# A change to a kernel

A Trainium2 kernel in raw Bass. Each change is traced through the code before it is run; then its result is given, and at the end why.

## The inputs

From the reference program:

~~~python
kernel_name = 'mk_dlrm_tower_d1_rec_r8_85b26d'
~~~

The reference program's inputs, by name, type and shape:

~~~text
dense_ctx: float32 [2048, 16]
ids: int32 [2048, 32]
tbl_0: float32 [1250, 256]
tbl_1: float32 [1250, 256]
tbl_2: float32 [12500, 256]
tbl_3: float32 [12500, 256]
tbl_4: float32 [1000, 256]
tbl_5: float32 [1250, 256]
tbl_6: float32 [12500, 256]
tbl_7: float32 [1000, 256]
tbl_8: float32 [1000, 256]
tbl_9: float32 [12500, 256]
tbl_10: float32 [1250, 256]
tbl_11: float32 [1250, 256]
tbl_12: float32 [1250, 256]
tbl_13: float32 [1000, 256]
tbl_14: float32 [1250, 256]
tbl_15: float32 [1250, 256]
tbl_16: float32 [1000, 256]
tbl_17: float32 [1250, 256]
tbl_18: float32 [1000, 256]
tbl_19: float32 [1250, 256]
tbl_20: float32 [1250, 256]
tbl_21: float32 [12500, 256]
tbl_22: float32 [1250, 256]
tbl_23: float32 [12500, 256]
tbl_24: float32 [1250, 256]
tbl_25: float32 [12500, 256]
tbl_26: float32 [1250, 256]
tbl_27: float32 [12500, 256]
tbl_28: float32 [1250, 256]
tbl_29: float32 [1000, 256]
tbl_30: float32 [1000, 256]
tbl_31: float32 [1000, 256]
W_top1: float32 [512, 512]
b_top1: float32 [512]
W_top2: float32 [512, 256]
b_top2: float32 [256]
W_top3: float32 [256, 1]
~~~

## The kernel

This version passes the check below.

~~~python
from contextlib import ExitStack
import concourse.bass as bass
from concourse import mybir
F32 = mybir.dt.float32
F32R = mybir.dt.float32r
I32 = mybir.dt.int32
U32 = mybir.dt.uint32
ALU = mybir.AluOpType
ACT = mybir.ActivationFunctionType
P = 128
N_FIELDS = 32
QUAD = P // N_FIELDS
PICKS = 4
FPU = 4
SPG = P // FPU
BLOCK = 64
GROUP = 256
def dlrm_tower(nc, index_t, base_t, pick_ids, pick_tables, dense_t, table, w1_t, b1_t, w2, b2_t, w3_t, out):
    D = table.shape[1]
    ND = dense_t.shape[1]
    H1, H2 = w2.shape
    HALVES = D // P
    UNITS = (N_FIELDS - PICKS) // FPU
    SUBS = BLOCK // SPG
    GATHERS = UNITS * SUBS
    BLOCKS = index_t.shape[1] // GATHERS
    FQ, TQ = BLOCK // QUAD, P // QUAD
    TILES = BLOCKS // 2
    BPG = GROUP // BLOCK
    JOBS = pick_ids.shape[0]
    M1C, M2C = H1 // P, H2 // P
    KC = N_FIELDS // QUAD
    V = pick_tables[0].shape[0]
    VC = 8
    VP = V // VC
    ROWS, COLS = 8, 3
    PIECES = VC * D // 512
    assert HALVES == 2 and ND <= N_FIELDS and VP * VC == V and VP <= P and JOBS == PICKS * BLOCKS // BPG
    with ExitStack() as ctx:
        def sb(name, shape, dt=F32):
            return ctx.enter_context(nc.sbuf_tensor(name, shape, dt))
        def pb(name, shape):
            return ctx.enter_context(nc.psum_tensor(name, shape, F32))
        def sem(name):
            return ctx.enter_context(nc.semaphore(name))
        raw = sb("raw", [P, BLOCKS, GATHERS], U32)
        base = sb("base", [P, GATHERS], U32)
        index = sb("index", [P, BLOCKS, GATHERS], U32)
        rows = [sb(f"rows{r}", [P, SUBS, D]) for r in range(ROWS)]
        cols = [sb(f"cols{r}", [P, HALVES, BLOCK, N_FIELDS]) for r in range(COLS)]
        stage = [sb(f"stage{g}", [P, HALVES, GROUP, PICKS]) for g in range(2)]
        pairs = [sb(f"pairs{p}", [P, KC, P]) for p in range(2)]
        hidden1 = sb("hidden1", [P, M1C, P])
        hidden2 = sb("hidden2", [P, M2C, P])
        score = sb("score", [1, 2, P])
        w1_sb = sb("w1_sb", [P, KC, H1])
        w2_sb = sb("w2_sb", [P, M1C, H2])
        w3_sb = sb("w3_sb", [P, M2C])
        b1_sb = sb("b1_sb", [P, M1C])
        b2_sb = sb("b2_sb", [P, M2C])
        identity = sb("identity", [P, P])
        minus_identity = sb("minus_identity", [P, P], F32R)
        row_number = sb("row_number", [VP, VC])
        pick_id = sb("pick_id", [JOBS, GROUP], I32)
        pick_id_f = sb("pick_id_f", [JOBS, GROUP])
        one_hot = [sb(f"one_hot{k}", [VP, VC, GROUP], F32R) for k in range(2)]
        table_raw = [flat[0:VP, :].rearrange("p (c d) -> p c d", c=VC) for flat in
                     [stage[g][:, :, :, :].rearrange("p h s j -> p (h s j)") for g in range(2)] +
                     [cols[COLS - 1][:, h, :, :].rearrange("p s f -> p (s f)") for h in range(HALVES)]]
        table_hi = sb("table_hi", [VP, PICKS, VC, D], F32R)
        table_lo = sb("table_lo", [VP, PICKS, VC, D], F32R)
        ps_turn = [pb(f"ps_turn{k}", [P, HALVES, BLOCK, FPU]) for k in range(2)]
        ps_gram = [pb(f"ps_gram{k}", [P, FQ, N_FIELDS]) for k in range(2)]
        ps_l1 = pb("ps_l1", [P, M1C, P])
        ps_l23 = pb("ps_l23", [P, 512])
        ps_pick = pb("ps_pick", [P, HALVES, GROUP])
        ps_ids = pb("ps_ids", [P, 512])
        ps_low = [ps_l1[0:VP, :, :].rearrange("p m b -> p (m b)"), ps_l23[0:VP, :]]
        index_loaded = [sem(f"index_loaded{i}") for i in range(2)]
        index_ready = sem("index_ready")
        gathered = [sem(f"gathered{r}") for r in range(ROWS)]
        transposed, cols_ready = sem("transposed"), sem("cols_ready")
        gram_done, pairs_ready = sem("gram_done"), sem("pairs_ready")
        pairs_zeroed = sem("pairs_zeroed")
        dense_loaded = [sem(f"dense_loaded{p}") for p in range(2)]
        identity_zeroed, identity_ready, minus_ready = sem("identity_zeroed"), sem("identity_ready"), sem("minus_ready")
        numbers_ready = sem("numbers_ready")
        w1_loaded, w_loaded = sem("w1_loaded"), sem("w_loaded")
        ids_loaded, ids_ready, ids_spread = sem("ids_loaded"), sem("ids_ready"), sem("ids_spread")
        table_loaded = [sem(f"table_loaded{j}") for j in range(PICKS)]
        hi_ready, low_done, lo_ready = sem("hi_ready"), sem("low_done"), sem("lo_ready")
        one_hot_ready, picked = sem("one_hot_ready"), sem("picked")
        stage_ready, picks_placed = sem("stage_ready"), sem("picks_placed")
        l1_done, hidden1_ready = sem("l1_done"), sem("hidden1_ready")
        l2_done, hidden2_ready = sem("l2_done"), sem("hidden2_ready")
        l3_done, score_ready = sem("l3_done"), sem("score_ready")
        stored = [sem(f"stored{p}") for p in range(2)]
        block = ctx.enter_context(nc.Block())
        @block.sync
        def _(sp):
            sp.dma_start(base[:, :], base_t).then_inc(index_loaded[0], 16)
            index_v = index_t.rearrange("p (t g) -> p t g", t=BLOCKS)
            sp.dma_start(raw[:, 0:1, :], index_v[:, 0:1, :]).then_inc(index_loaded[0], 16)
            sp.dma_start(raw[:, 1:BLOCKS, :], index_v[:, 1:BLOCKS, :]).then_inc(index_loaded[1], 16)
            sp.dma_start(pick_id[:, :], pick_ids).then_inc(ids_loaded, 16)
            def load_table(j):
                sp.dma_start(table_raw[j], pick_tables[j].rearrange("(p c) d -> p c d", c=VC)
                             ).then_inc(table_loaded[j], 16)
            def load_dense(n):
                sp.dma_start(pairs[n % 2][0:ND, 0, :], dense_t[n]).then_inc(dense_loaded[n % 2], 16)
            for j in range(PICKS):
                load_table(j)
            sp.wait_ge(pairs_zeroed, 2)
            load_dense(0)
            load_dense(1)
            sp.dma_start(w1_sb[:, :, :], w1_t).then_inc(w1_loaded, 16)
            sp.dma_start(b1_sb[:, :], b1_t).then_inc(w_loaded, 16)
            sp.dma_start(b2_sb[:, :], b2_t).then_inc(w_loaded, 16)
            sp.dma_start(w3_sb[:, :], w3_t).then_inc(w_loaded, 16)
            sp.dma_start(w2_sb[:, :, :], w2.rearrange("(m p) n -> p m n", p=P)).then_inc(w_loaded, 16)
            for n in range(TILES):
                if n + 2 < TILES:
                    sp.wait_ge(l1_done, n + 1)
                    load_dense(n + 2)
                sp.wait_ge(score_ready, n + 1)
                sp.dma_start(out[n:n + 1, :], score[:, n % 2, :]).then_inc(stored[n % 2], 16)
            for p in range(2):
                sp.wait_ge(stored[p], 16 * (TILES // 2))
        @block.gpsimd
        def _(pool):
            pool.memset(identity[:, :], 0.0).then_inc(identity_zeroed, 1)
            pool.iota(row_number[:, :], [[1, VC]], base=0, channel_multiplier=VC,
                      allow_small_or_imprecise_dtypes=True).then_inc(numbers_ready, 1)
            pool.wait_ge(identity_zeroed, 1)
            pool.affine_select(out=identity[:, :], in_=identity[:, :], compare_op=ALU.not_equal, fill=1.0,
                               base=0, pattern=[[-1, P]], channel_multiplier=1).then_inc(identity_ready, 1)
            pool.wait_ge(index_ready, 1)
            for t in range(BLOCKS):
                if t == 1:
                    pool.wait_ge(index_ready, 2)
                for u in range(UNITS):
                    x = UNITS * t + u
                    if x >= ROWS:
                        pool.wait_ge(transposed, x - ROWS + 1)
                    for k in range(SUBS):
                        pool.indirect_dma_start(
                            out=rows[x % ROWS][:, k, :], out_offset=None, in_=table,
                            in_offset=bass.IndirectOffsetOnAxis(ap=index[:, t, SUBS * u + k:SUBS * u + k + 1], axis=0),
                        ).then_inc(gathered[x % ROWS], 16)
        @block.tensor
        def _(pe):
            def transposes(x):
                pe.wait_ge(gathered[x % ROWS], 16 * SUBS * (x // ROWS + 1))
                if x >= 2:
                    pe.wait_ge(cols_ready, x - 1)
                for h in range(HALVES):
                    for k in range(SUBS):
                        last = pe.transpose(ps_turn[x % 2][:, h, SPG * k:SPG * (k + 1), :],
                                            rows[x % ROWS][:, k, h * P:(h + 1) * P], identity[:, :])
                last.then_inc(transposed, 1)
            def split_table(j):
                pe.wait_ge(hi_ready, j + 1)
                raw_v = table_raw[j].rearrange("p c d -> p (c d)")
                hi_v = table_hi[:, j, :, :].rearrange("p c d -> p (c d)")
                for i in range(PIECES):
                    x = PIECES * j + i
                    if x >= 2:
                        pe.wait_ge(lo_ready, x - 1)
                    pe.matmul(ps_low[x % 2], identity[0:VP, 0:VP], raw_v[:, 512 * i:512 * (i + 1)],
                              start=True, stop=False)
                    pe.matmul(ps_low[x % 2], minus_identity[0:VP, 0:VP], hi_v[:, 512 * i:512 * (i + 1)],
                              start=False, stop=True).then_inc(low_done, 1)
            def spread_ids(q):
                pe.matmul(ps_ids[0:VP, 0:GROUP], identity[0:JOBS, q:q + 1].broadcast_to([JOBS, VP]), pick_id_f[:, :],
                          start=True, stop=True).then_inc(ids_spread, 1)
            def pick(q, h):
                j = q % PICKS
                if h == 0:
                    pe.wait_ge(one_hot_ready, q + 1)
                    if q + 1 < JOBS:
                        spread_ids(q + 1)
                    if q < PICKS:
                        pe.wait_ge(lo_ready, PIECES * (j + 1))
                    if q >= 1:
                        pe.wait_ge(stage_ready, q)
                for c in range(VC):
                    pe.matmul(ps_pick[:, h, :], table_hi[:, j, c, h * P:(h + 1) * P], one_hot[q % 2][:, c, :],
                              start=(c == 0), stop=False)
                    last = pe.matmul(ps_pick[:, h, :], table_lo[:, j, c, h * P:(h + 1) * P], one_hot[q % 2][:, c, :],
                                     start=False, stop=(c == VC - 1))
                if h == HALVES - 1:
                    last.then_inc(picked, 1)
            def gram(b, part):
                if part == 0:
                    pe.wait_ge(cols_ready, UNITS * (b + 1))
                    pe.wait_ge(picks_placed, b + 1)
                    if b >= 2:
                        pe.wait_ge(pairs_ready, b - 1)
                for g in range(FQ // 2 * part, FQ // 2 * (part + 1)):
                    for h in range(HALVES):
                        for j in range(QUAD):
                            x = cols[b % COLS][:, h, QUAD * g + j, :]
                            last = pe.matmul(ps_gram[b % 2][N_FIELDS * j:N_FIELDS * (j + 1), g, :],
                                             x, x, start=(h == 0), stop=(h == HALVES - 1))
                if part == 1:
                    last.then_inc(gram_done, 1)
            def layer1(n):
                pe.wait_ge(pairs_ready, 2 * (n + 1))
                pe.wait_ge(dense_loaded[n % 2], 16 * (n // 2 + 1))
                if n == 0:
                    pe.wait_ge(w1_loaded, 16)
                else:
                    pe.wait_ge(hidden1_ready, n)
                for m in range(M1C):
                    for c in range(KC):
                        last = pe.matmul(ps_l1[:, m, :], w1_sb[:, c, m * P:(m + 1) * P], pairs[n % 2][:, c, :],
                                         start=(c == 0), stop=(c == KC - 1))
                last.then_inc(l1_done, 1)
            def layer2(n):
                pe.wait_ge(hidden1_ready, n + 1)
                if n == 0:
                    pe.wait_ge(w_loaded, 64)
                else:
                    pe.wait_ge(score_ready, n)
                for m in range(M2C):
                    for c in range(M1C):
                        last = pe.matmul(ps_l23[:, m * P:(m + 1) * P], w2_sb[:, c, m * P:(m + 1) * P],
                                         hidden1[:, c, :], start=(c == 0), stop=(c == M1C - 1))
                last.then_inc(l2_done, 1)
            def layer3(n):
                pe.wait_ge(hidden2_ready, n + 1)
                for m in range(M2C):
                    last = pe.matmul(ps_l23[0:1, H2:H2 + P], w3_sb[:, m:m + 1], hidden2[:, m, :],
                                     start=(m == 0), stop=(m == M2C - 1))
                last.then_inc(l3_done, 1)
            pe.wait_ge(identity_ready, 1)
            pe.wait_ge(ids_ready, 1)
            spread_ids(0)
            pe.wait_ge(minus_ready, 1)
            for t in range(BLOCKS):
                for u in range(UNITS):
                    transposes(UNITS * t + u)
                    if t == 0 and u >= UNITS - PICKS:
                        split_table(u - (UNITS - PICKS))
                    if t == 1 and u < PICKS:
                        pick(u, 0)
                        pick(u, 1)
                    if t == 2 and u == 0:
                        gram(0, 0)
                        gram(0, 1)
                    if t >= 2 and u in (1, 2):
                        gram(t - 1, u - 1)
                    if t >= 3 and t % 2 == 1:
                        if u == 1:
                            layer2((t - 3) // 2)
                        if u == 3:
                            layer3((t - 3) // 2)
                    q = PICKS + 2 * ((t - 1) // 2)
                    if 1 <= t and q < JOBS:
                        if t % 2 == 1 and u >= 4:
                            pick(q + (u - 4) // 2, (u - 4) % 2)
                        if t % 2 == 0 and u == 3:
                            pick(q + 1, 1)
                    if t >= 2 and t % 2 == 0 and u == 6:
                        layer1((t - 2) // 2)
            gram(BLOCKS - 1, 0)
            gram(BLOCKS - 1, 1)
            layer1(TILES - 1)
            layer2(TILES - 1)
            layer3(TILES - 1)
        @block.scalar
        def _(act):
            def evacuate(t, u):
                x = UNITS * t + u
                act.wait_ge(transposed, x + 1)
                if u == 0 and t >= COLS:
                    act.wait_ge(gram_done, t - COLS + 1)
                act.copy(cols[t % COLS][:, :, :, FPU * u:FPU * (u + 1)], ps_turn[x % 2][:, :, :, :]
                         ).then_inc(cols_ready, 1)
            def take_pick(q):
                act.wait_ge(picked, q + 1)
                act.copy(stage[q // PICKS % 2][:, :, :, q % PICKS], ps_pick[:, :, :]).then_inc(stage_ready, 1)
            def place(b):
                act.wait_ge(stage_ready, PICKS * (b // BPG + 1))
                if b >= COLS:
                    act.wait_ge(gram_done, b - COLS + 1)
                s = BLOCK * (b % BPG)
                act.copy(cols[b % COLS][:, :, :, N_FIELDS - PICKS:N_FIELDS],
                         stage[b // BPG % 2][:, :, s:s + BLOCK, :]).then_inc(picks_placed, 1)
            def relu1(n):
                act.wait_ge(l1_done, n + 1)
                if n == 0:
                    act.wait_ge(w_loaded, 64)
                else:
                    act.wait_ge(l2_done, n)
                for m in range(M1C):
                    last = act.activation(hidden1[:, m, :], ps_l1[:, m, :], ACT.Relu, bias=b1_sb[:, m:m + 1])
                last.then_inc(hidden1_ready, 1)
            act.wait_ge(identity_ready, 1)
            act.mul(minus_identity[:, :], identity[:, :], -1.0).then_inc(minus_ready, 1)
            for t in range(BLOCKS):
                for u in range(UNITS):
                    if t == 0 and u >= UNITS - PICKS:
                        j = u - (UNITS - PICKS)
                        act.wait_ge(table_loaded[j], 16)
                        act.copy(table_hi[:, j, :, :], table_raw[j]).then_inc(hi_ready, 1)
                    evacuate(t, u)
                    if t == 1 and u < PICKS:
                        take_pick(u)
                    if t == 1 and u == PICKS:
                        place(0)
                    if t >= 2 and u == 0:
                        place(t - 1)
                    q = PICKS + 2 * ((t - 1) // 2)
                    if 1 <= t and q < JOBS:
                        if t % 2 == 1 and u == 5:
                            take_pick(q)
                        if t % 2 == 0 and u == 3:
                            take_pick(q + 1)
                    if t >= 2 and t % 2 == 0 and u == 6:
                        relu1((t - 2) // 2)
            place(BLOCKS - 1)
            relu1(TILES - 1)
        @block.vector
        def _(dve):
            def make_index(t0, t1):
                n = t1 - t0
                dve.tensor_tensor(index[:, t0:t1, :], raw[:, t0:t1, :],
                                  base[:, :].unsqueeze(1).broadcast_to([P, n, GATHERS]), ALU.add).then_inc(index_ready, 1)
            def make_one_hot(q):
                dve.wait_ge(ids_spread, q + 1)
                if q >= 2:
                    dve.wait_ge(picked, q - 1)
                for c in range(VC):
                    last = dve.tensor_scalar(one_hot[q % 2][:, c, :], ps_ids[0:VP, 0:GROUP], row_number[:, c:c + 1],
                                             1.0, ALU.is_equal, ALU.mult)
                last.then_inc(one_hot_ready, 1)
            def regroup(f):
                n, u = f // 2, f % 2
                dve.wait_ge(gram_done, f + 1)
                if n >= 2 and u == 0:
                    dve.wait_ge(l1_done, n - 1)
                for q in range(QUAD):
                    c0 = 1 if q == 0 else 0
                    for j in range(QUAD):
                        last = dve.tensor_copy(
                            pairs[n % 2][N_FIELDS * q:N_FIELDS * (q + 1), c0:KC, TQ * j + FQ * u:TQ * j + FQ * (u + 1)]
                            .rearrange("p c g -> p g c"),
                            ps_gram[f % 2][N_FIELDS * j:N_FIELDS * (j + 1), :, KC * q + c0:KC * (q + 1)])
                last.then_inc(pairs_ready, 1)
            def relu2(n):
                dve.wait_ge(l2_done, n + 1)
                if n == 0:
                    dve.wait_ge(w_loaded, 64)
                for m in range(M2C):
                    last = dve.tensor_scalar(hidden2[:, m, :], ps_l23[:, m * P:(m + 1) * P], b2_sb[:, m:m + 1],
                                             0.0, ALU.add, ALU.max)
                last.then_inc(hidden2_ready, 1)
            def take_score(n):
                dve.wait_ge(l3_done, n + 1)
                if n >= 2:
                    dve.wait_ge(stored[n % 2], 16 * (n // 2))
                dve.tensor_copy(score[:, n % 2, :], ps_l23[0:1, H2:H2 + P]).then_inc(score_ready, 1)
            for p in range(2):
                dve.memset(pairs[p][0:N_FIELDS, 0, :], 0.0).then_inc(pairs_zeroed, 1)
            dve.wait_ge(index_loaded[0], 32)
            make_index(0, 1)
            dve.wait_ge(index_loaded[1], 16)
            make_index(1, BLOCKS)
            dve.wait_ge(ids_loaded, 16)
            dve.tensor_copy(pick_id_f[:, :], pick_id[:, :]).then_inc(ids_ready, 1)
            for x in range(PICKS * PIECES):
                j, i = x // PIECES, x % PIECES
                dve.wait_ge(low_done, x + 1)
                dve.tensor_copy(table_lo[:, j, :, :].rearrange("p c d -> p (c d)")[:, 512 * i:512 * (i + 1)],
                                ps_low[x % 2]).then_inc(lo_ready, 1)
            dve.wait_ge(numbers_ready, 1)
            for q in range(PICKS):
                make_one_hot(q)
            for t in range(1, BLOCKS + 1):
                q = PICKS + 2 * ((t - 1) // 2)
                if t % 2 == 1 and q < JOBS:
                    make_one_hot(q)
                if t % 2 == 1 and t >= 3:
                    relu2((t - 3) // 2)
                if t == 2:
                    regroup(0)
                if t >= 2:
                    regroup(t - 1)
                if t % 2 == 1 and t >= 3:
                    take_score((t - 3) // 2)
                if t % 2 == 1 and q < JOBS:
                    make_one_hot(q + 1)
            relu2(TILES - 1)
            take_score(TILES - 1)
def kernel(**inputs):
    import numpy as np
    import concourse.bacc as bacc
    from concourse.bass_utils import run_bass_kernel_spmd
    nc = bacc.Bacc("TRN2", target_bir_lowering=False, num_devices=1)
    arrays = {}
    def dram(name, a):
        a = np.ascontiguousarray(a)
        arrays[f"in_{name}"] = a
        return nc.dram_tensor(f"in_{name}", a.shape, mybir.dt.from_np(a.dtype), kind="ExternalInput").ap()
    ids = np.asarray(inputs["ids"])
    n_samples = ids.shape[0]
    tiles, blocks, groups = n_samples // P, n_samples // BLOCK, n_samples // GROUP
    tables = [np.asarray(inputs[f"tbl_{f}"]) for f in range(N_FIELDS)]
    smallest = min(t.shape[0] for t in tables)
    picks = [f for f in range(N_FIELDS) if tables[f].shape[0] == smallest][-PICKS:]
    held = [f for f in range(N_FIELDS) if f not in picks]
    order = held + picks
    units = len(held) // FPU
    starts = np.cumsum([0] + [tables[f].shape[0] for f in held])[:-1].astype(np.uint32)
    index_t = ids[:, held].reshape(blocks, BLOCK // SPG, SPG, units, FPU).transpose(2, 4, 0, 3, 1)
    index_t = dram("index_t", index_t.reshape(P, -1).astype(np.uint32))
    base_t = dram("base_t", np.repeat(np.tile(starts.reshape(units, FPU).T, (SPG, 1)), BLOCK // SPG, axis=1))
    table = dram("table", np.concatenate([tables[f] for f in held]))
    pick_ids = dram("pick_ids", ids[:, picks].reshape(groups, GROUP, PICKS).transpose(0, 2, 1)
                    .reshape(groups * PICKS, GROUP).astype(np.int32))
    pick_tables = [dram(f"tbl_{f}", tables[f]) for f in picks]
    dense = np.asarray(inputs["dense_ctx"])
    nd = dense.shape[1]
    dense_t = dram("dense_t", dense.reshape(tiles, P // QUAD, QUAD, nd).transpose(0, 3, 2, 1).reshape(tiles, nd, P))
    w1 = np.asarray(inputs["W_top1"])
    kc = N_FIELDS // QUAD
    w1_t = np.zeros((QUAD, N_FIELDS, kc, w1.shape[1]), w1.dtype)
    for i in range(N_FIELDS):
        for k in range(i + 1, N_FIELDS):
            a, b = min(order[i], order[k]), max(order[i], order[k])
            w1_t[k // kc, i, k % kc] = w1[a * (2 * N_FIELDS - 1 - a) // 2 + b - a - 1]
    w1_t[0, 0:nd, 0] = w1[N_FIELDS * (N_FIELDS - 1) // 2:]
    w1_t = dram("w1_t", w1_t.reshape(P, kc, -1))
    w2 = dram("W_top2", inputs["W_top2"])
    b1_t, b2_t, w3_t = (dram(n, np.asarray(inputs[n]).reshape(-1, P).T) for n in ("b_top1", "b_top2", "W_top3"))
    out = nc.dram_tensor("scores", (tiles, P), F32, kind="ExternalOutput").ap()
    dlrm_tower(nc, index_t, base_t, pick_ids, pick_tables, dense_t, table, w1_t, b1_t, w2, b2_t, w3_t, out)
    result = run_bass_kernel_spmd(nc, [arrays], core_ids=[0])
    scores = np.asarray(result.results[0]["scores"])
    return scores.reshape(tiles, QUAD, P // QUAD).transpose(0, 2, 1).reshape(n_samples, 1)
~~~

## The check

Each version is built for the chip and then run in the instruction-level simulator with its race detector on. The run must end, and the outputs must be finite and agree with the reference within bounds. A version can fail by a data race, a semaphore race, a deadlock, NaN or inf, wrong values, a read of memory that it has not written, or a refusal by the build. The simulator fills memory that was never written with NaN and refuses most reads of bytes that still belong to an earlier tile. The race detector takes semaphore waits and drains, with what follows from them, as order. Queue order serves between TensorE's matmuls and transposes, except in the row-tile case below; on another engine it does not order a compute instruction's write after an earlier compute instruction's read, whatever the distance. It also counts as data races, when nothing orders them, two engines on one PSUM bank and 32-partition quadrant, reads included; two matmuls from different row tiles of one tiling mode into one bank and quadrant; and two Pool instructions in which different Q7 cores both read or both write the same 16 partitions, the cores being counted from each operand's start partition. A wait on an engine's compute instruction covers its earlier compute instructions. Most reads of SBUF or PSUM bytes last written under another tensor's name are refused, padding included.

## Change 1, to the kernel above

~~~diff
--- before.py
+++ after.py
@@ -20,22 +20,29 @@
     ND = dense_t.shape[1]
     H1, H2 = w2.shape
     HALVES = D // P
+    ALL = N_FIELDS // FPU
     UNITS = (N_FIELDS - PICKS) // FPU
     SUBS = BLOCK // SPG
-    GATHERS = UNITS * SUBS
+    GATHERS = ALL * SUBS
     BLOCKS = index_t.shape[1] // GATHERS
     FQ, TQ = BLOCK // QUAD, P // QUAD
     TILES = BLOCKS // 2
     BPG = GROUP // BLOCK
-    JOBS = pick_ids.shape[0]
+    JOBS = PICKS * pick_ids.shape[0]
     M1C, M2C = H1 // P, H2 // P
     KC = N_FIELDS // QUAD
     V = pick_tables[0].shape[0]
     VC = 8
     VP = V // VC
-    ROWS, COLS = 8, 3
+    ROWS, COLS, TURNS = 8, 3, 3
     PIECES = VC * D // 512
-    assert HALVES == 2 and ND <= N_FIELDS and VP * VC == V and VP <= P and JOBS == PICKS * BLOCKS // BPG
+    assert HALVES == 2 and ND <= N_FIELDS and VP * VC == V and VP <= P and BPG == PICKS == 4
+    def units(t):
+        return ALL if t < BPG else UNITS
+    def unit(t, u):
+        return ALL * min(t, BPG) + UNITS * max(t - BPG, 0) + u
+    def gram_parts(t):
+        return {2: (0, 4), 3: (4, 8), 4: (8, 12), 5: (12, 16)} if t % 2 == 1 else {1: (0, 6), 2: (6, 11), 3: (11, 16)}
     with ExitStack() as ctx:
         def sb(name, shape, dt=F32):
             return ctx.enter_context(nc.sbuf_tensor(name, shape, dt))
@@ -61,21 +68,19 @@
         identity = sb("identity", [P, P])
         minus_identity = sb("minus_identity", [P, P], F32R)
         row_number = sb("row_number", [VP, VC])
-        pick_id = sb("pick_id", [JOBS, GROUP], I32)
-        pick_id_f = sb("pick_id_f", [JOBS, GROUP])
+        pick_id = [sb(f"pick_id{k}", [VP, 2, GROUP], I32) for k in range(2)]
         one_hot = [sb(f"one_hot{k}", [VP, VC, GROUP], F32R) for k in range(2)]
         table_raw = [flat[0:VP, :].rearrange("p (c d) -> p c d", c=VC) for flat in
-                     [stage[g][:, :, :, :].rearrange("p h s j -> p (h s j)") for g in range(2)] +
-                     [cols[COLS - 1][:, h, :, :].rearrange("p s f -> p (s f)") for h in range(HALVES)]]
+                     [cols[COLS - 1][:, h, :, :].rearrange("p s f -> p (s f)") for h in range(HALVES)] +
+                     [stage[1][:, :, :, :].rearrange("p h s j -> p (h s j)")] * 2]
         table_hi = sb("table_hi", [VP, PICKS, VC, D], F32R)
         table_lo = sb("table_lo", [VP, PICKS, VC, D], F32R)
-        ps_turn = [pb(f"ps_turn{k}", [P, HALVES, BLOCK, FPU]) for k in range(2)]
+        ps_turn = [pb(f"ps_turn{k}", [P, HALVES, BLOCK, FPU]) for k in range(TURNS)]
         ps_gram = [pb(f"ps_gram{k}", [P, FQ, N_FIELDS]) for k in range(2)]
         ps_l1 = pb("ps_l1", [P, M1C, P])
-        ps_l23 = pb("ps_l23", [P, 512])
         ps_pick = pb("ps_pick", [P, HALVES, GROUP])
-        ps_ids = pb("ps_ids", [P, 512])
-        ps_low = [ps_l1[0:VP, :, :].rearrange("p m b -> p (m b)"), ps_l23[0:VP, :]]
+        ps_ids = pb("ps_ids", [P, GROUP])
+        ps_low = [ps_l1[0:VP, :, :].rearrange("p m b -> p (m b)"), ps_pick[0:VP, :, :].rearrange("p h s -> p (h s)")]
         index_loaded = [sem(f"index_loaded{i}") for i in range(2)]
         index_ready = sem("index_ready")
         gathered = [sem(f"gathered{r}") for r in range(ROWS)]
@@ -86,11 +91,12 @@
         identity_zeroed, identity_ready, minus_ready = sem("identity_zeroed"), sem("identity_ready"), sem("minus_ready")
         numbers_ready = sem("numbers_ready")
         w1_loaded, w_loaded = sem("w1_loaded"), sem("w_loaded")
-        ids_loaded, ids_ready, ids_spread = sem("ids_loaded"), sem("ids_ready"), sem("ids_spread")
+        ids_loaded, ids_spread = [sem(f"ids_loaded{k}") for k in range(2)], sem("ids_spread")
         table_loaded = [sem(f"table_loaded{j}") for j in range(PICKS)]
         hi_ready, low_done, lo_ready = sem("hi_ready"), sem("low_done"), sem("lo_ready")
         one_hot_ready, picked = sem("one_hot_ready"), sem("picked")
         stage_ready, picks_placed = sem("stage_ready"), sem("picks_placed")
+        last_pairs_ready = sem("last_pairs_ready")
         l1_done, hidden1_ready = sem("l1_done"), sem("hidden1_ready")
         l2_done, hidden2_ready = sem("l2_done"), sem("hidden2_ready")
         l3_done, score_ready = sem("l3_done"), sem("score_ready")
@@ -102,23 +108,36 @@
             index_v = index_t.rearrange("p (t g) -> p t g", t=BLOCKS)
             sp.dma_start(raw[:, 0:1, :], index_v[:, 0:1, :]).then_inc(index_loaded[0], 16)
             sp.dma_start(raw[:, 1:BLOCKS, :], index_v[:, 1:BLOCKS, :]).then_inc(index_loaded[1], 16)
-            sp.dma_start(pick_id[:, :], pick_ids).then_inc(ids_loaded, 16)
+            def load_ids(m):
+                g, j = m // 2, 2 * (m % 2)
+                sp.dma_start(pick_id[m % 2][:, :, :], pick_ids[g, j:j + 2, :].unsqueeze(0).broadcast_to([VP, 2, GROUP])
+                             ).then_inc(ids_loaded[m % 2], 16)
             def load_table(j):
                 sp.dma_start(table_raw[j], pick_tables[j].rearrange("(p c) d -> p c d", c=VC)
                              ).then_inc(table_loaded[j], 16)
             def load_dense(n):
                 sp.dma_start(pairs[n % 2][0:ND, 0, :], dense_t[n]).then_inc(dense_loaded[n % 2], 16)
-            for j in range(PICKS):
-                load_table(j)
+            load_table(0)
+            load_table(1)
+            load_ids(0)
+            load_ids(1)
             sp.wait_ge(pairs_zeroed, 2)
             load_dense(0)
             load_dense(1)
+            sp.wait_ge(table_loaded[0], 16)
+            load_table(2)
+            sp.wait_ge(table_loaded[1], 16)
             sp.dma_start(w1_sb[:, :, :], w1_t).then_inc(w1_loaded, 16)
             sp.dma_start(b1_sb[:, :], b1_t).then_inc(w_loaded, 16)
             sp.dma_start(b2_sb[:, :], b2_t).then_inc(w_loaded, 16)
             sp.dma_start(w3_sb[:, :], w3_t).then_inc(w_loaded, 16)
             sp.dma_start(w2_sb[:, :, :], w2.rearrange("(m p) n -> p m n", p=P)).then_inc(w_loaded, 16)
+            sp.wait_ge(low_done, 3 * PIECES)
+            load_table(3)
             for n in range(TILES):
+                if n + 2 < JOBS // 2:
+                    sp.wait_ge(ids_spread, 2 * (n + 1))
+                    load_ids(n + 2)
                 if n + 2 < TILES:
                     sp.wait_ge(l1_done, n + 1)
                     load_dense(n + 2)
@@ -138,8 +157,8 @@
             for t in range(BLOCKS):
                 if t == 1:
                     pool.wait_ge(index_ready, 2)
-                for u in range(UNITS):
-                    x = UNITS * t + u
+                for u in range(units(t)):
+                    x = unit(t, u)
                     if x >= ROWS:
                         pool.wait_ge(transposed, x - ROWS + 1)
                     for k in range(SUBS):
@@ -151,15 +170,18 @@
         def _(pe):
             def transposes(x):
                 pe.wait_ge(gathered[x % ROWS], 16 * SUBS * (x // ROWS + 1))
-                if x >= 2:
-                    pe.wait_ge(cols_ready, x - 1)
+                if x >= TURNS:
+                    pe.wait_ge(cols_ready, x - TURNS + 1)
                 for h in range(HALVES):
                     for k in range(SUBS):
-                        last = pe.transpose(ps_turn[x % 2][:, h, SPG * k:SPG * (k + 1), :],
+                        last = pe.transpose(ps_turn[x % TURNS][:, h, SPG * k:SPG * (k + 1), :],
                                             rows[x % ROWS][:, k, h * P:(h + 1) * P], identity[:, :])
                 last.then_inc(transposed, 1)
             def split_table(j):
                 pe.wait_ge(hi_ready, j + 1)
+                if j == 3:
+                    pe.wait_ge(hidden1_ready, 1)
+                    pe.wait_ge(stage_ready, 2)
                 raw_v = table_raw[j].rearrange("p c d -> p (c d)")
                 hi_v = table_hi[:, j, :, :].rearrange("p c d -> p (c d)")
                 for i in range(PIECES):
@@ -170,17 +192,12 @@
                               start=True, stop=False)
                     pe.matmul(ps_low[x % 2], minus_identity[0:VP, 0:VP], hi_v[:, 512 * i:512 * (i + 1)],
                               start=False, stop=True).then_inc(low_done, 1)
-            def spread_ids(q):
-                pe.matmul(ps_ids[0:VP, 0:GROUP], identity[0:JOBS, q:q + 1].broadcast_to([JOBS, VP]), pick_id_f[:, :],
-                          start=True, stop=True).then_inc(ids_spread, 1)
             def pick(q, h):
                 j = q % PICKS
                 if h == 0:
                     pe.wait_ge(one_hot_ready, q + 1)
-                    if q + 1 < JOBS:
-                        spread_ids(q + 1)
                     if q < PICKS:
-                        pe.wait_ge(lo_ready, PIECES * (j + 1))
+                        pe.wait_ge(lo_ready, PIECES * (3 if j < 2 else 4))
                     if q >= 1:
                         pe.wait_ge(stage_ready, q)
                 for c in range(VC):
@@ -190,27 +207,30 @@
                                      start=False, stop=(c == VC - 1))
                 if h == HALVES - 1:
                     last.then_inc(picked, 1)
-            def gram(b, part):
-                if part == 0:
-                    pe.wait_ge(cols_ready, UNITS * (b + 1))
-                    pe.wait_ge(picks_placed, b + 1)
+            def gram(b, g0, g1):
+                if g0 == 0:
+                    pe.wait_ge(cols_ready, unit(b + 1, 0))
+                    if b >= BPG:
+                        pe.wait_ge(picks_placed, b - BPG + 1)
                     if b >= 2:
                         pe.wait_ge(pairs_ready, b - 1)
-                for g in range(FQ // 2 * part, FQ // 2 * (part + 1)):
+                for g in range(g0, g1):
                     for h in range(HALVES):
                         for j in range(QUAD):
                             x = cols[b % COLS][:, h, QUAD * g + j, :]
                             last = pe.matmul(ps_gram[b % 2][N_FIELDS * j:N_FIELDS * (j + 1), g, :],
                                              x, x, start=(h == 0), stop=(h == HALVES - 1))
-                if part == 1:
+                if g1 == FQ:
                     last.then_inc(gram_done, 1)
             def layer1(n):
                 pe.wait_ge(pairs_ready, 2 * (n + 1))
+                if n == TILES - 1:
+                    pe.wait_ge(last_pairs_ready, 1)
                 pe.wait_ge(dense_loaded[n % 2], 16 * (n // 2 + 1))
                 if n == 0:
                     pe.wait_ge(w1_loaded, 16)
                 else:
-                    pe.wait_ge(hidden1_ready, n)
+                    pe.wait_ge(score_ready, n)
                 for m in range(M1C):
                     for c in range(KC):
                         last = pe.matmul(ps_l1[:, m, :], w1_sb[:, c, m * P:(m + 1) * P], pairs[n % 2][:, c, :],
@@ -220,73 +240,75 @@
                 pe.wait_ge(hidden1_ready, n + 1)
                 if n == 0:
                     pe.wait_ge(w_loaded, 64)
-                else:
-                    pe.wait_ge(score_ready, n)
+                    pe.wait_ge(lo_ready, PIECES * PICKS)
                 for m in range(M2C):
                     for c in range(M1C):
-                        last = pe.matmul(ps_l23[:, m * P:(m + 1) * P], w2_sb[:, c, m * P:(m + 1) * P],
+                        last = pe.matmul(ps_l1[:, m, :], w2_sb[:, c, m * P:(m + 1) * P],
                                          hidden1[:, c, :], start=(c == 0), stop=(c == M1C - 1))
                 last.then_inc(l2_done, 1)
             def layer3(n):
                 pe.wait_ge(hidden2_ready, n + 1)
                 for m in range(M2C):
-                    last = pe.matmul(ps_l23[0:1, H2:H2 + P], w3_sb[:, m:m + 1], hidden2[:, m, :],
+                    last = pe.matmul(ps_l1[0:1, M2C, :], w3_sb[:, m:m + 1], hidden2[:, m, :],
                                      start=(m == 0), stop=(m == M2C - 1))
                 last.then_inc(l3_done, 1)
             pe.wait_ge(identity_ready, 1)
-            pe.wait_ge(ids_ready, 1)
-            spread_ids(0)
             pe.wait_ge(minus_ready, 1)
             for t in range(BLOCKS):
-                for u in range(UNITS):
-                    transposes(UNITS * t + u)
-                    if t == 0 and u >= UNITS - PICKS:
-                        split_table(u - (UNITS - PICKS))
-                    if t == 1 and u < PICKS:
-                        pick(u, 0)
-                        pick(u, 1)
-                    if t == 2 and u == 0:
-                        gram(0, 0)
-                        gram(0, 1)
-                    if t >= 2 and u in (1, 2):
-                        gram(t - 1, u - 1)
-                    if t >= 3 and t % 2 == 1:
-                        if u == 1:
-                            layer2((t - 3) // 2)
-                        if u == 3:
-                            layer3((t - 3) // 2)
-                    q = PICKS + 2 * ((t - 1) // 2)
-                    if 1 <= t and q < JOBS:
-                        if t % 2 == 1 and u >= 4:
-                            pick(q + (u - 4) // 2, (u - 4) % 2)
-                        if t % 2 == 0 and u == 3:
-                            pick(q + 1, 1)
-                    if t >= 2 and t % 2 == 0 and u == 6:
-                        layer1((t - 2) // 2)
-            gram(BLOCKS - 1, 0)
-            gram(BLOCKS - 1, 1)
+                for u in range(units(t)):
+                    transposes(unit(t, u))
+                    if t == 1 and u in (4, 5, 6):
+                        split_table(u - 4)
+                    if t == 3 and u == 6:
+                        split_table(3)
+                    if 2 <= t and t % 2 == 0 and t - 2 < JOBS and u in (3, 4):
+                        pick(t - 2, u - 3)
+                    if 2 <= t and t % 2 == 0 and t - 2 < JOBS and u == 6:
+                        pick(t - 1, 0)
+                    if 3 <= t and t % 2 == 1 and t - 3 < JOBS and u == 0:
+                        pick(t - 2, 1)
+                    if t >= 3 and t % 2 == 1 and u == 1:
+                        layer1((t - 3) // 2)
+                    if t >= 1 and u in gram_parts(t):
+                        gram(t - 1, *gram_parts(t)[u])
+                    if t >= 4 and t % 2 == 0 and u == 0:
+                        layer2((t - 4) // 2)
+                    if t >= 4 and t % 2 == 0 and u == 4:
+                        layer3((t - 4) // 2)
+            layer2(TILES - 2)
+            gram(BLOCKS - 1, 0, FQ)
+            layer3(TILES - 2)
             layer1(TILES - 1)
             layer2(TILES - 1)
             layer3(TILES - 1)
         @block.scalar
         def _(act):
             def evacuate(t, u):
-                x = UNITS * t + u
+                x = unit(t, u)
                 act.wait_ge(transposed, x + 1)
                 if u == 0 and t >= COLS:
                     act.wait_ge(gram_done, t - COLS + 1)
-                act.copy(cols[t % COLS][:, :, :, FPU * u:FPU * (u + 1)], ps_turn[x % 2][:, :, :, :]
+                act.copy(cols[t % COLS][:, :, :, FPU * u:FPU * (u + 1)], ps_turn[x % TURNS][:, :, :, :]
                          ).then_inc(cols_ready, 1)
+            def make_hi(j):
+                act.wait_ge(table_loaded[j], 16)
+                act.copy(table_hi[:, j, :, :], table_raw[j]).then_inc(hi_ready, 1)
+            def spread_ids(q):
+                m = q // 2
+                act.wait_ge(ids_loaded[m % 2], 16 * (m // 2 + 1))
+                if q >= 1:
+                    act.wait_ge(one_hot_ready, q)
+                act.copy(ps_ids[0:VP, :], pick_id[m % 2][:, q % 2, :]).then_inc(ids_spread, 1)
             def take_pick(q):
                 act.wait_ge(picked, q + 1)
                 act.copy(stage[q // PICKS % 2][:, :, :, q % PICKS], ps_pick[:, :, :]).then_inc(stage_ready, 1)
             def place(b):
-                act.wait_ge(stage_ready, PICKS * (b // BPG + 1))
+                act.wait_ge(stage_ready, PICKS * (b // BPG))
                 if b >= COLS:
                     act.wait_ge(gram_done, b - COLS + 1)
                 s = BLOCK * (b % BPG)
                 act.copy(cols[b % COLS][:, :, :, N_FIELDS - PICKS:N_FIELDS],
-                         stage[b // BPG % 2][:, :, s:s + BLOCK, :]).then_inc(picks_placed, 1)
+                         stage[(b // BPG - 1) % 2][:, :, s:s + BLOCK, :]).then_inc(picks_placed, 1)
             def relu1(n):
                 act.wait_ge(l1_done, n + 1)
                 if n == 0:
@@ -298,29 +320,39 @@
                 last.then_inc(hidden1_ready, 1)
             act.wait_ge(identity_ready, 1)
             act.mul(minus_identity[:, :], identity[:, :], -1.0).then_inc(minus_ready, 1)
+            spread_ids(0)
             for t in range(BLOCKS):
-                for u in range(UNITS):
-                    if t == 0 and u >= UNITS - PICKS:
-                        j = u - (UNITS - PICKS)
-                        act.wait_ge(table_loaded[j], 16)
-                        act.copy(table_hi[:, j, :, :], table_raw[j]).then_inc(hi_ready, 1)
+                for u in range(units(t)):
+                    if t == 1 and u in (4, 5, 6):
+                        make_hi(u - 4)
+                    if t == 3 and u == 6:
+                        make_hi(3)
                     evacuate(t, u)
-                    if t == 1 and u < PICKS:
-                        take_pick(u)
-                    if t == 1 and u == PICKS:
-                        place(0)
-                    if t >= 2 and u == 0:
+                    if t >= 2 and t % 2 == 0 and t - 2 < JOBS and u == 4:
+                        take_pick(t - 2)
+                    if t >= 3 and t % 2 == 1 and t - 3 < JOBS and u == 0:
+                        take_pick(t - 2)
+                    if t > BPG and (t - 1) % BPG == 0 and u == 0:
                         place(t - 1)
-                    q = PICKS + 2 * ((t - 1) // 2)
-                    if 1 <= t and q < JOBS:
-                        if t % 2 == 1 and u == 5:
-                            take_pick(q)
-                        if t % 2 == 0 and u == 3:
-                            take_pick(q + 1)
-                    if t >= 2 and t % 2 == 0 and u == 6:
-                        relu1((t - 2) // 2)
-            place(BLOCKS - 1)
-            relu1(TILES - 1)
+                    if t > BPG and t % BPG != 0 and u == 5:
+                        place(t)
+                    if t >= 2 and t % 2 == 0 and t < JOBS and u == 3:
+                        spread_ids(t)
+                    if t % 2 == 1 and t < JOBS and u == 2:
+                        spread_ids(t)
+                    if t >= 3 and t % 2 == 1 and u == 3:
+                        relu1((t - 3) // 2)
+            last = TILES - 1
+            act.wait_ge(gram_done, BLOCKS)
+            for q in range(QUAD):
+                c0 = 1 if q == 0 else 0
+                for j in range(QUAD // 2, QUAD):
+                    moved = act.copy(
+                        pairs[last % 2][N_FIELDS * q:N_FIELDS * (q + 1), c0:KC, TQ * j + FQ:TQ * j + 2 * FQ]
+                        .rearrange("p c g -> p g c"),
+                        ps_gram[(BLOCKS - 1) % 2][N_FIELDS * j:N_FIELDS * (j + 1), :, KC * q + c0:KC * (q + 1)])
+            moved.then_inc(last_pairs_ready, 1)
+            relu1(last)
         @block.vector
         def _(dve):
             def make_index(t0, t1):
@@ -331,10 +363,9 @@
                 dve.wait_ge(ids_spread, q + 1)
                 if q >= 2:
                     dve.wait_ge(picked, q - 1)
-                for c in range(VC):
-                    last = dve.tensor_scalar(one_hot[q % 2][:, c, :], ps_ids[0:VP, 0:GROUP], row_number[:, c:c + 1],
-                                             1.0, ALU.is_equal, ALU.mult)
-                last.then_inc(one_hot_ready, 1)
+                dve.tensor_tensor(one_hot[q % 2][:, :, :], ps_ids[0:VP, :].unsqueeze(1).broadcast_to([VP, VC, GROUP]),
+                                  row_number[:, :].unsqueeze(2).broadcast_to([VP, VC, GROUP]), ALU.is_equal
+                                  ).then_inc(one_hot_ready, 1)
             def regroup(f):
                 n, u = f // 2, f % 2
                 dve.wait_ge(gram_done, f + 1)
@@ -342,7 +373,7 @@
                     dve.wait_ge(l1_done, n - 1)
                 for q in range(QUAD):
                     c0 = 1 if q == 0 else 0
-                    for j in range(QUAD):
+                    for j in range(QUAD // 2 if f == BLOCKS - 1 else QUAD):
                         last = dve.tensor_copy(
                             pairs[n % 2][N_FIELDS * q:N_FIELDS * (q + 1), c0:KC, TQ * j + FQ * u:TQ * j + FQ * (u + 1)]
                             .rearrange("p c g -> p g c"),
@@ -353,44 +384,44 @@
                 if n == 0:
                     dve.wait_ge(w_loaded, 64)
                 for m in range(M2C):
-                    last = dve.tensor_scalar(hidden2[:, m, :], ps_l23[:, m * P:(m + 1) * P], b2_sb[:, m:m + 1],
+                    last = dve.tensor_scalar(hidden2[:, m, :], ps_l1[:, m, :], b2_sb[:, m:m + 1],
                                              0.0, ALU.add, ALU.max)
                 last.then_inc(hidden2_ready, 1)
             def take_score(n):
                 dve.wait_ge(l3_done, n + 1)
                 if n >= 2:
                     dve.wait_ge(stored[n % 2], 16 * (n // 2))
-                dve.tensor_copy(score[:, n % 2, :], ps_l23[0:1, H2:H2 + P]).then_inc(score_ready, 1)
+                dve.tensor_copy(score[:, n % 2, :], ps_l1[0:1, M2C, :]).then_inc(score_ready, 1)
             for p in range(2):
                 dve.memset(pairs[p][0:N_FIELDS, 0, :], 0.0).then_inc(pairs_zeroed, 1)
             dve.wait_ge(index_loaded[0], 32)
             make_index(0, 1)
             dve.wait_ge(index_loaded[1], 16)
             make_index(1, BLOCKS)
-            dve.wait_ge(ids_loaded, 16)
-            dve.tensor_copy(pick_id_f[:, :], pick_id[:, :]).then_inc(ids_ready, 1)
-            for x in range(PICKS * PIECES):
-                j, i = x // PIECES, x % PIECES
-                dve.wait_ge(low_done, x + 1)
-                dve.tensor_copy(table_lo[:, j, :, :].rearrange("p c d -> p (c d)")[:, 512 * i:512 * (i + 1)],
-                                ps_low[x % 2]).then_inc(lo_ready, 1)
             dve.wait_ge(numbers_ready, 1)
-            for q in range(PICKS):
-                make_one_hot(q)
+            def take_lo(j):
+                for i in range(PIECES):
+                    x = PIECES * j + i
+                    dve.wait_ge(low_done, x + 1)
+                    dve.tensor_copy(table_lo[:, j, :, :].rearrange("p c d -> p (c d)")[:, 512 * i:512 * (i + 1)],
+                                    ps_low[x % 2]).then_inc(lo_ready, 1)
+            make_one_hot(0)
             for t in range(1, BLOCKS + 1):
-                q = PICKS + 2 * ((t - 1) // 2)
-                if t % 2 == 1 and q < JOBS:
-                    make_one_hot(q)
-                if t % 2 == 1 and t >= 3:
-                    relu2((t - 3) // 2)
-                if t == 2:
-                    regroup(0)
-                if t >= 2:
-                    regroup(t - 1)
-                if t % 2 == 1 and t >= 3:
-                    take_score((t - 3) // 2)
-                if t % 2 == 1 and q < JOBS:
-                    make_one_hot(q + 1)
+                if t == 1:
+                    take_lo(0)
+                    take_lo(1)
+                    take_lo(2)
+                if t % 2 == 1 and t < JOBS:
+                    make_one_hot(t)
+                if t == 3:
+                    take_lo(3)
+                if t % 2 == 0 and t >= 4:
+                    relu2((t - 4) // 2)
+                regroup(t - 1)
+                if t % 2 == 0 and t >= 4:
+                    take_score((t - 4) // 2)
+                if t % 2 == 0 and t < JOBS:
+                    make_one_hot(t)
             relu2(TILES - 1)
             take_score(TILES - 1)
 def kernel(**inputs):
@@ -409,16 +440,14 @@
     tables = [np.asarray(inputs[f"tbl_{f}"]) for f in range(N_FIELDS)]
     smallest = min(t.shape[0] for t in tables)
     picks = [f for f in range(N_FIELDS) if tables[f].shape[0] == smallest][-PICKS:]
-    held = [f for f in range(N_FIELDS) if f not in picks]
-    order = held + picks
-    units = len(held) // FPU
-    starts = np.cumsum([0] + [tables[f].shape[0] for f in held])[:-1].astype(np.uint32)
-    index_t = ids[:, held].reshape(blocks, BLOCK // SPG, SPG, units, FPU).transpose(2, 4, 0, 3, 1)
+    order = [f for f in range(N_FIELDS) if f not in picks] + picks
+    units = N_FIELDS // FPU
+    starts = np.cumsum([0] + [tables[f].shape[0] for f in order])[:-1].astype(np.uint32)
+    index_t = ids[:, order].reshape(blocks, BLOCK // SPG, SPG, units, FPU).transpose(2, 4, 0, 3, 1)
     index_t = dram("index_t", index_t.reshape(P, -1).astype(np.uint32))
     base_t = dram("base_t", np.repeat(np.tile(starts.reshape(units, FPU).T, (SPG, 1)), BLOCK // SPG, axis=1))
-    table = dram("table", np.concatenate([tables[f] for f in held]))
-    pick_ids = dram("pick_ids", ids[:, picks].reshape(groups, GROUP, PICKS).transpose(0, 2, 1)
-                    .reshape(groups * PICKS, GROUP).astype(np.int32))
+    table = dram("table", np.concatenate([tables[f] for f in order]))
+    pick_ids = dram("pick_ids", ids[:, picks].reshape(groups, GROUP, PICKS).transpose(0, 2, 1)[1:].astype(np.int32))
     pick_tables = [dram(f"tbl_{f}", tables[f]) for f in picks]
     dense = np.asarray(inputs["dense_ctx"])
     nd = dense.shape[1]
~~~

### Trace

1. The hunks, in order.
- Constants: `GATHERS` 16, `TURNS` 3, `JOBS = BLOCKS-4`; blocks 0-3 get 8 units, later ones 7.
- Buffers: two `pick_id` tiles `[VP,2,256]`; `table_raw` 0,1 in `cols[2]`, 2,3 both in `stage[1]`; `ps_l23` removed; `ps_low` is `ps_l1` and `ps_pick`.
- Semaphores: `ids_loaded[2]`, `last_pairs_ready`; `ids_ready` removed.
- SP: broadcast `load_ids`, delayed tables.
- Pool: `unit(t,u)`.
- PE: three turn banks, new waits in `split_table`, `pick`, `gram` and the layers; layers 2 and 3 in `ps_l1`; new schedule.
- ACT: `make_hi`, `spread_ids` into `ps_ids`, shifted `place`, half of the last regroup.
- DVE: one-hot by `tensor_tensor`, `take_lo`, new schedule.
- Host: picks appended to `table`, group 0 dropped from `pick_ids`.

2. PSUM space. `ps_turn` 3×2048 B, `ps_gram` 2×2048, `ps_l1` 2048 (`ps_low` takes 512 columns, so M1C=4), `ps_pick` 2048: seven banks. `ps_ids`, 1024 B, is alone in the eighth. SBUF grows by 2048 B for `pick_id` and 16 B per block for `raw` and `index`; no total is formed.

3. Raw tables. D=256, PIECES=4. Can `evacuate(2,0)` overwrite tables 0 and 1 in `cols[2]` early? It waits `transposed >= 17`. `transposes(16)` follows `split_table(0..2)` (t=1) on PE, and each split waited `hi_ready`, so both the PE reads and the `make_hi` reads come before it. `load_table(3)` into `stage[1]` waits `low_done >= 12`, the last read of table 2, itself after `hi_ready >= 3`. `take_pick(4)` (t=6) writes `stage[1]` after `picked >= 5`, later on PE than `split_table(3)`. All aliases are views under the owning tensor's name.

4. `ps_low` sharing. Pieces 0-11 finish before `pick(0,0)` (t=2,u=3), which waits `lo_ready >= 12`; `layer1(0)` (t=3,u=1) follows on PE. Piece 12 writes `ps_l1`: `hidden1_ready >= 1` shows `relu1(0)` is done. Piece 13 writes `ps_pick`: `stage_ready >= 2` shows `take_pick(1)` is done. Afterwards `layer2(0)` and `pick(2,0)` both wait `lo_ready >= 16`. No two engines meet in either bank.

5. `ps_l1` for three layers. The chain is `layer1(n)`, `l1_done`, `relu1`, `hidden1_ready n+1`, `layer2`, `l2_done`, `relu2`, `hidden2_ready`, `layer3`, `l3_done`, `take_score`, and `score_ready n+1` gates `layer1(n+1)`. The dropped `hidden1_ready, n` wait follows from `score_ready, n`. The old slice `H2:H2+P` within 512 gives M2C ≤ 3, so index `M2C` is in bounds. Each accumulation group ends before the next `start=True` in the bank.

6. Ids. `q` gives `m=q//2`, group `q//4`, field `2*(m%2)+q%2 = q%4`, which matches `j = q % PICKS`. For q=7: m=3, `pick_id[1]`, wait `ids_loaded[1] >= 32`. `load_ids(3)` waits `ids_spread >= 4`, so both readers of m=1 are done and the earlier wait for 16 has passed. `spread_ids(q)` waits `one_hot_ready >= q` before it overwrites `ps_ids`; `make_one_hot(q)` waits `ids_spread >= q+1`, and `picked >= q-1` for its buffer. Legality: the Trainium skill, "PSUM — Partial Sum Buffer", allows 4-byte ScalarE writes and one PSUM tensor input per VectorE instruction; the copy writes fp32 and the compare has one PSUM input. "DMA: Bandwidth & Descriptors" allows a repeating source; both sides are int32, so no cast occurs. On an int32 source for a ScalarE copy the Trainium skill does not say; that stays open.

7. Placement. Blocks 0-3 get fields 28-31 from unit 7 (index columns 14, 15). Places run 4 (t=5,u=0), 5, 6, 7 (u=5), 8 (t=9,u=0), so block b yields `picks_placed = b-3`, the value `gram` awaits. `place(4)` waits `stage_ready >= 4`, raised by `take_pick(3)` just before it, and reads `stage[0]`; `place(8)` waits 8 and reads `stage[1]`, filled by q=4-7. Does `take_pick(8)` (t=10) overwrite `stage[0]` under `place(7)`? `gram(7)` at t=8 waited `picks_placed >= 4`, and `picked >= 9` comes later on PE. The last block is 3 mod 4 and is placed at u=5.

8. Turn banks and columns. `transposes(x)` waits `cols_ready >= x-2`, the evacuation of x-3, same bank. `gram(b)` waits `unit(b+1,0)`: 8 for b=0, 32 for b=3, 39 for b=4, the exact totals. The parts cover g=0-15 in both parities, and `gram_done` rises at `g1 == 16`.

9. Cycles, first trips. DVE t=1: `take_lo(0..2)` needs PE t=1,u=4-6, which needs `make_hi`; ACT's earlier `spread_ids(1)` needs only one-hot 0. `make_one_hot(2)` needs `regroup(1)` (PE t=2,u=3), `spread_ids(2)` (ACT t=2,u=3) and `picked >= 1` (u=4); none needs one-hot 2. At t=3, `make_one_hot(3)` needs `picked >= 2` (u=0) and `spread_ids(3)` (u=2); `take_lo(3)` then serves `split_table(3)`, whose table loads after t=1.

10. Cycles, middle and end. At t=6: `layer2(1)` needs `relu1(1)` (ACT t=5,u=3); `pick(5,0)` needs one-hot 5 (DVE t=5). At t=7, `layer1(2)` needs `pairs_ready >= 6` and `score_ready >= 2`, both DVE t=6. `spread_ids(6)` needs `load_ids(3)`, issued after `score_ready >= 1` from t=4. The loop leaves `layer1` at TILES-2 and layers 2 and 3 at TILES-3; the tail supplies the rest, in the order DVE awaits them: `relu2`, `regroup`, `take_score`. Every wait points backwards.

11. Split last regroup. DVE reads `ps_gram[1]` partitions 0-63 (j=0,1), ACT 64-127 (j=2,3): one bank, different quadrants, which the check does not count. Destinations are columns 16-31 and 48-63 against 80-95 and 112-127, disjoint, and `c0` spares the dense rows. `gram_done >= BLOCKS` also covers the read of that `pairs` buffer by `layer1(TILES-3)`. `layer1(TILES-1)` waits both `pairs_ready` and `last_pairs_ready`. ACT's neighbours are the last `evacuate` and `relu1`, on other buffers. Whether a ScalarE copy may move partitions 64-95 to 0-31 the Trainium skill does not say.

12. Weighing. No unordered access, ambiguous wait, cycle or index error was found. The riskiest new access is `split_table(3)` writing `ps_l1` and `ps_pick` in mid-stream, closed by `pe.wait_ge(hidden1_ready, 1)`, `pe.wait_ge(stage_ready, 2)` and the later waits for `lo_ready >= 16`. What remains is a possible build refusal: SBUF space, the int32 ScalarE source, or the partition-shifted ScalarE copy. The version is expected to pass.

Verdict before the run: it passes the check (chance of passing: 80 in 100).

### Result

The version passed the check. It also gave the right result on a Trainium2 chip.

## Why change 1 passed

A near version failed with a data race:

~~~text
PsumBankConflict: PSUM bank conflict (core 0): Activation READ(ps_gram1) and the earlier DVE READ(ps_gram1) both use PSUM bank 4, partitions 0-31, and nothing orders them: the earlier instruction is DVE instruction #593 and engine Activation is only synchronized with DVE instructions through #570.
Prior Instruction I-10653 : DVE TensorCopy out=[dt.float32@pairs1_set+32784:[[1024, 32], [1, 16], [128, 8]]] in=[dt.float32@ps_gram1_set+8:[[512, 32], [32, 16], [1, 8]]] 
Current Instruction I-9884 : ACT TensorCopy wait:S[gram_done]>=32 out=[dt.float32@pairs1_set+65552:[[1024, 32], [1, 16], [128, 8]]] in=[dt.float32@ps_gram1_set+16:[[512, 32], [32, 16], [1, 8]]] 
~~~

From that version to this one:

~~~diff
--- before.py
+++ after.py
@@ -345,10 +345,11 @@
             last = TILES - 1
             act.wait_ge(gram_done, BLOCKS)
-            for q in range(QUAD // 2, QUAD):
-                for j in range(QUAD):
+            for q in range(QUAD):
+                c0 = 1 if q == 0 else 0
+                for j in range(QUAD // 2, QUAD):
                     moved = act.copy(
-                        pairs[last % 2][N_FIELDS * q:N_FIELDS * (q + 1), :, TQ * j + FQ:TQ * j + 2 * FQ]
+                        pairs[last % 2][N_FIELDS * q:N_FIELDS * (q + 1), c0:KC, TQ * j + FQ:TQ * j + 2 * FQ]
                         .rearrange("p c g -> p g c"),
-                        ps_gram[(BLOCKS - 1) % 2][N_FIELDS * j:N_FIELDS * (j + 1), :, KC * q:KC * (q + 1)])
+                        ps_gram[(BLOCKS - 1) % 2][N_FIELDS * j:N_FIELDS * (j + 1), :, KC * q + c0:KC * (q + 1)])
             moved.then_inc(last_pairs_ready, 1)
             relu1(last)
@@ -371,7 +372,7 @@
                 if n >= 2 and u == 0:
                     dve.wait_ge(l1_done, n - 1)
-                for q in range(QUAD // 2 if f == BLOCKS - 1 else QUAD):
+                for q in range(QUAD):
                     c0 = 1 if q == 0 else 0
-                    for j in range(QUAD):
+                    for j in range(QUAD // 2 if f == BLOCKS - 1 else QUAD):
                         last = dve.tensor_copy(
                             pairs[n % 2][N_FIELDS * q:N_FIELDS * (q + 1), c0:KC, TQ * j + FQ * u:TQ * j + FQ * (u + 1)]
~~~

The change holds most narrowly in the last regroup, which ACT and DVE now share. Both engines wait only for `gram_done` to reach 32 and then read `ps_gram[1]` with nothing between them. The Trainium skill, "PSUM — Partial Sum Buffer", states that two engines on one bank and 32-partition quadrant collide, reads included, while different quadrants of one bank run clean.

The source partitions are `N_FIELDS * j:N_FIELDS * (j + 1)`, so `j` selects the quadrant. DVE runs `for j in range(QUAD // 2 if f == BLOCKS - 1 else QUAD)`, partitions 0-63. ACT runs `for j in range(QUAD // 2, QUAD)`, partitions 64-127. No quadrant is shared.

The near version split on `q`, which selects source columns (`KC * q`) and destination partitions, and let both engines run every `j`. The message shows this: DVE `I-10653` reads `ps_gram1_set+8` (q=1) and ACT `I-9884` reads `ps_gram1_set+16` (q=2), different columns, both in bank 4, partitions 0-31. The message and the skill page agree.

Because ACT now covers q=0, it also carries `c0 = 1 if q == 0 else 0`, which keeps it off the dense rows in `pairs[...][0:ND, 0, :]`. In the earlier passing kernel DVE alone read `ps_gram`.

The trace in hindsight. Step 11 decided it: it placed DVE on partitions 0-63 and ACT on 64-127 and noted `c0`. Step 2's SBUF growth only leaves out 8 B for `base`, which also goes from 14 to 16 columns. Step 12 named `split_table(3)` as the riskiest access; the only failing run shown points at the split regroup instead, and no run without the `split_table(3)` waits is shown. Step 2 formed no SBUF total; for BLOCKS the message's `gram_done]>=32` gives 32. The build, the simulator pass and the correct chip run settle the three open doubts for this kernel: SBUF space, the int32 source of the ScalarE copy, and the partition-shifted ScalarE copy.

To carry over. When the evacuation of one PSUM bank is split between ScalarE and VectorE with no wait between them, check that the split index selects source 32-partition quadrants and not columns. Also check that any skip guard such as `c0` is carried into the second engine's loop.
